# One shared SBUF row buffer for features and product slots, with store chunks that grow tile by tile into the rows of finished tiles

A Trainium2 kernel in raw Bass, reviewed for correctness before it was run.

## The reference

~~~python
import numpy as np
import jax
import jax.numpy as jnp
def _softmax(x, axis=-1):
    return jax.nn.softmax(x, axis=axis)
def _gelu(x):
    return jax.nn.gelu(x, approximate=True)
def _silu(x):
    return jax.nn.silu(x)
def _sigmoid(x):
    return jax.nn.sigmoid(x)
def _layernorm(x, axis=-1, eps=1e-05):
    m = jnp.mean(x, axis=axis, keepdims=True)
    v = jnp.var(x, axis=axis, keepdims=True)
    return (x - m) / jnp.sqrt(v + eps)
def _scatter_add(tgt, idx, src, axis=0):
    return tgt.at[idx].add(src)
def _segment_sum(src, seg, n):
    return jax.ops.segment_sum(src, seg, n)
kernel_name = 'mk_rec_standalone_d1_rec_r8_252215'
def setup_inputs(seed: int=0):
    np.random.seed(seed)
    _w = jnp.asarray
    def _rec_inputs():
        import jax
        import jax.numpy as jnp
        _rk = jax.random.key(seed)
        r_x = -0.000123307 + 1.00004 * jax.random.normal(jax.random.fold_in(_rk, 1), (512, 40, 128), jnp.float32)
        return r_x
    r_x = _rec_inputs()
    def _L0_rec_setup():
        import jax, jax.numpy as jnp
        import numpy as np
        NUM_FEAT = 40
        EMBED_DIM = 128
        BATCH = 256
        _I, _J = np.triu_indices(NUM_FEAT, k=1)
        PAIR_I = jnp.asarray(_I, dtype=jnp.int32)
        PAIR_J = jnp.asarray(_J, dtype=jnp.int32)
        key = jax.random.key(seed)
        k1, k2 = jax.random.split(key)
        x = jax.random.normal(k1, (BATCH, NUM_FEAT, EMBED_DIM), dtype=jnp.float32)
        W = jax.random.normal(k2, (EMBED_DIM, EMBED_DIM), dtype=jnp.float32) * (1.0 / np.sqrt(EMBED_DIM))
        return {'x': x, 'W': W}
    _L0_rec_all = _L0_rec_setup()
    _L0_rec_in = {k: v for k, v in _L0_rec_all.items() if k in ('W',)}
    del _L0_rec_all
    return {'r_x': r_x, 'L0_rec_W': _L0_rec_in['W']}
def reference(r_x, L0_rec_W):
    import jax
    import jax.numpy as jnp
    def _L0_rec_ref(x, W):
        import jax, jax.numpy as jnp
        import numpy as np
        NUM_FEAT = 40
        EMBED_DIM = 128
        BATCH = 256
        _I, _J = np.triu_indices(NUM_FEAT, k=1)
        PAIR_I = jnp.asarray(_I, dtype=jnp.int32)
        PAIR_J = jnp.asarray(_J, dtype=jnp.int32)
        proj = jnp.einsum('bnd,ed->bne', x, W)
        out = proj[:, PAIR_I, :] * proj[:, PAIR_J, :]
        return out
    y = _L0_rec_ref(r_x, L0_rec_W)
    return y
_drawn_inputs = setup_inputs
def setup_inputs(seed=0):
    import zlib
    import numpy as np
    out = dict(_drawn_inputs(seed))
    spreads = {}
    factors = {}
    for name, (base, spread) in spreads.items():
        noise = np.random.default_rng([zlib.crc32(name.encode()), seed]).standard_normal(out[name].shape)
        drawn = base * np.exp(spread * noise) if base else spread * noise
        out[name] = jnp.asarray(drawn.astype(out[name].dtype))
    for name, factor in factors.items():
        out[name] = (out[name] * factor).astype(out[name].dtype)
    return out
~~~

## The kernel before

This version passed the check below.

~~~python
import numpy as np
import concourse.bass as bass
from concourse import mybir
from contextlib import ExitStack
P = 128
FEATURES = 40
DIM = 128
PAIRS = FEATURES * (FEATURES - 1) // 2
FIRST_PAIR = [i * (FEATURES - 1) - i * (i - 1) // 2 for i in range(FEATURES)]
GROUP = 2
BANK_FEATURES = 2048 // (4 * DIM)
GROUPS = FEATURES // GROUP
FIRST_LOADS = [(36, 40), (28, 36), (0, 28)]
SLOTS = 3
CHUNK = 78
CHUNKS = PAIRS // CHUNK
assert CHUNKS * CHUNK == PAIRS
assert GROUPS * GROUP == FEATURES and GROUPS % 2 == 0 and GROUP <= BANK_FEATURES
def group_range(group):
    return FEATURES - (group + 1) * GROUP, FEATURES - group * GROUP
def group_of(i):
    return (FEATURES - 1 - i) // GROUP
def chunk_range(k):
    return PAIRS - (k + 1) * CHUNK, PAIRS - k * CHUNK
def chunk_rows(low, high):
    rows = []
    for i in reversed(range(FEATURES - 1)):
        a, b = max(low, FIRST_PAIR[i]), min(high, FIRST_PAIR[i + 1])
        if a < b:
            rows.append((i, i + 1 + a - FIRST_PAIR[i], b - a, a - low))
    return rows
def pairwise_products(nc, x, w, out):
    fp32 = mybir.dt.float32
    ALU = mybir.AluOpType
    tiles = x.shape[0] // P
    assert x.shape[0] == tiles * P and 2 <= tiles <= 4
    with ExitStack() as ctx:
        def sbuf(name, shape):
            return ctx.enter_context(nc.sbuf_tensor(name, shape, fp32))
        def psum(name, shape):
            return ctx.enter_context(nc.psum_tensor(name, shape, fp32))
        def sem(name):
            return ctx.enter_context(nc.semaphore(name))
        feats = sbuf("feats", [P, tiles, FEATURES, DIM])
        products = [sbuf(f"products{s}", [P, CHUNK, DIM]) for s in range(SLOTS)]
        x_turned = [sbuf(f"x_turned{k}", [DIM, GROUP, P]) for k in range(2)]
        w_in = sbuf("w_in", [DIM, DIM])
        w_turned = sbuf("w_turned", [DIM, DIM])
        identity = sbuf("identity", [P, P])
        turned_ps = [psum(f"turned_ps{k}", [DIM, BANK_FEATURES, P]) for k in range(2)]
        proj_ps = [psum(f"proj_ps{k}", [P, BANK_FEATURES, DIM]) for k in range(2)]
        w_ps = psum("w_ps", [DIM, DIM])
        w_loaded = sem("w_loaded")
        first_loaded = [sem(f"first_loaded{k}") for k in range(len(FIRST_LOADS))]
        tiles_loaded = sem("tiles_loaded")
        identity_zeroed = sem("identity_zeroed")
        identity_made = sem("identity_made")
        w_in_ps = sem("w_in_ps")
        w_ready = sem("w_ready")
        group_turned = sem("group_turned")
        x_turned_ready = sem("x_turned_ready")
        group_projected = sem("group_projected")
        proj_ready = sem("proj_ready")
        chunk_ready = sem("chunk_ready")
        stored = [sem(f"stored{s}") for s in range(SLOTS)]
        block = ctx.enter_context(nc.Block())
        @block.sync
        def _(sp):
            for k, (a, b) in enumerate(FIRST_LOADS):
                sp.dma_start(feats[:, 0, a:b, :], x[0:P, a:b, :]).then_inc(first_loaded[k], 16)
            for tile in range(1, tiles):
                sp.dma_start(feats[:, tile, :, :], x[tile * P:(tile + 1) * P, :, :]).then_inc(tiles_loaded, 16)
            for tile in range(tiles):
                for k in range(CHUNKS):
                    low, high = chunk_range(k)
                    c = tile * CHUNKS + k
                    sp.wait_ge(chunk_ready, c + 1)
                    sp.dma_start(out[tile * P:(tile + 1) * P, low:high, :],
                                 products[c % SLOTS][:, :, :]).then_inc(stored[c % SLOTS], 16)
            for slot in range(SLOTS):
                sp.wait_ge(stored[slot], 16 * len(range(slot, tiles * CHUNKS, SLOTS)))
        @block.gpsimd
        def _(pool):
            pool.memset(identity[:, :], 0.0).then_inc(identity_zeroed, 1)
            pool.wait_ge(identity_zeroed, 1)
            pool.affine_select(out=identity[:, :], in_=identity[:, :], compare_op=ALU.not_equal, fill=1.0,
                               base=0, pattern=[[-1, P]], channel_multiplier=1).then_inc(identity_made, 1)
        @block.tensor
        def _(pe):
            def turn(tile, group):
                a, b = group_range(group)
                for n in range(a, b):
                    last = pe.transpose(turned_ps[group % 2][:, n - a, :], feats[:, tile, n, :], identity[:, :])
                last.then_inc(group_turned, 1)
            def project(before, group):
                pe.wait_ge(x_turned_ready, before + (group + 1))
                if group >= 2:
                    pe.wait_ge(proj_ready, before + (group - 1))
                for k in range(GROUP):
                    last = pe.matmul(proj_ps[group % 2][:, k, :], x_turned[group % 2][:, k, :], w_turned[:, :],
                                     start=True, stop=True)
                last.then_inc(group_projected, 1)
            def last_banks_left(before):
                pe.wait_ge(proj_ready, before + GROUPS)
            pe.wait_ge(identity_made, 1)
            pe.wait_ge(w_loaded, 16)
            pe.transpose(w_ps[:, :], w_in[:, :], identity[:, :]).then_inc(w_in_ps, 1)
            starts = {group_of(b - 1): k for k, (a, b) in enumerate(FIRST_LOADS)}
            pe.wait_ge(first_loaded[0], 16)
            turn(0, 0)
            pe.wait_ge(w_ready, 1)
            for group in range(1, GROUPS):
                if group in starts:
                    pe.wait_ge(first_loaded[starts[group]], 16)
                turn(0, group)
                project(0, group - 1)
            project(0, GROUPS - 1)
            last_banks_left(0)
            pe.wait_ge(tiles_loaded, 16 * (tiles - 1))
            for tile in range(1, tiles):
                turn(tile, 0)
                for group in range(1, GROUPS):
                    turn(tile, group)
                    project(tile * GROUPS, group - 1)
                project(tile * GROUPS, GROUPS - 1)
                last_banks_left(tile * GROUPS)
        @block.scalar
        def _(act):
            act.dma_start(w_in[:, :], w).then_inc(w_loaded, 16)
            act.wait_ge(w_in_ps, 1)
            act.copy(w_turned[:, :], w_ps[:, :]).then_inc(w_ready, 1)
            def carry_turned(tile, group):
                act.wait_ge(group_turned, tile * GROUPS + group + 1)
                act.copy(x_turned[group % 2][:, :, :], turned_ps[group % 2][:, 0:GROUP, :]).then_inc(x_turned_ready, 1)
            def carry_projected(tile, group):
                a, b = group_range(group)
                act.wait_ge(group_projected, tile * GROUPS + group + 1)
                act.copy(feats[:, tile, a:b, :], proj_ps[group % 2][:, 0:GROUP, :]).then_inc(proj_ready, 1)
            for tile in range(tiles):
                carry_turned(tile, 0)
                for group in range(1, GROUPS):
                    carry_turned(tile, group)
                    carry_projected(tile, group - 1)
                carry_projected(tile, GROUPS - 1)
        @block.vector
        def _(dve):
            for tile in range(tiles):
                seen = 0
                for k in range(CHUNKS):
                    c = tile * CHUNKS + k
                    if c >= SLOTS:
                        dve.wait_ge(stored[c % SLOTS], 16 * (c // SLOTS))
                    for i, j, count, place in chunk_rows(*chunk_range(k)):
                        if group_of(i) >= seen:
                            seen = group_of(i) + 1
                            dve.wait_ge(proj_ready, tile * GROUPS + seen)
                        last = dve.tensor_tensor(
                            products[c % SLOTS][:, place:place + count, :],
                            feats[:, tile, i:i + 1, :].broadcast_to([P, count, DIM]),
                            feats[:, tile, j:j + count, :], ALU.mult)
                    last.then_inc(chunk_ready, 1)
_INS = ["r_x", "L0_rec_W"]
def kernel(**inputs):
    import concourse.bacc as _bacc
    from concourse.bass_utils import run_bass_kernel_spmd as _run
    nc = _bacc.Bacc("TRN2", target_bir_lowering=False, num_devices=1)
    arrays, args = {}, []
    for name in _INS:
        a = np.ascontiguousarray(inputs[name])
        arrays[f"in_{name}_dram"] = a
        args.append(nc.dram_tensor(f"in_{name}_dram", a.shape, mybir.dt.from_np(a.dtype), kind="ExternalInput").ap())
    shape = (inputs["r_x"].shape[0], PAIRS, DIM)
    args.append(nc.dram_tensor("out_dram", shape, mybir.dt.float32, kind="ExternalOutput").ap())
    pairwise_products(nc, *args)
    r = _run(nc, [arrays], core_ids=[0])
    return r.results[0]["out_dram"]
~~~

## The change

The change puts the four tiles' features and the three product slots into one SBUF tensor, `rows`. Once a batch tile's products are computed, its 40 feature rows become room for later product slots. Chunks therefore grow from 78 pairs in the first tile to 87, 98 and 112, and the kernel issues 34 large stores instead of 40. A module-level assertion checks that each slot stays below the live features and overlaps only chunks at least three back, which the existing `stored` waits already cover.

~~~diff
--- before.py
+++ after.py
@@ -10,19 +10,36 @@
 GROUP = 2
 BANK_FEATURES = 2048 // (4 * DIM)
 GROUPS = FEATURES // GROUP
 FIRST_LOADS = [(36, 40), (28, 36), (0, 28)]
+ROOM = 248
+ROWS = ROOM + 4 * FEATURES
 SLOTS = 3
-CHUNK = 78
-CHUNKS = PAIRS // CHUNK
-assert CHUNKS * CHUNK == PAIRS
+CHUNK = [78, 87, 98, 112]
+FIRST_ROW = [[14, 170, 92], [201, 114, 27], [230, 132, 34], [20, 256, 144]]
+CHUNKS = [-(-PAIRS // size) for size in CHUNK]
+def slots_overlap_only_old_chunks():
+    spans = [(FIRST_ROW[tile][k % SLOTS], FIRST_ROW[tile][k % SLOTS] + CHUNK[tile], tile)
+             for tile in range(len(CHUNK)) for k in range(CHUNKS[tile])]
+    for c, (a, b, tile) in enumerate(spans):
+        if a < 0 or b > ROOM + tile * FEATURES:
+            return False
+        if any(a < to and start < b for start, to, _ in spans[max(0, c - SLOTS + 1):c]):
+            return False
+    return True
+assert slots_overlap_only_old_chunks()
 assert GROUPS * GROUP == FEATURES and GROUPS % 2 == 0 and GROUP <= BANK_FEATURES
 def group_range(group):
     return FEATURES - (group + 1) * GROUP, FEATURES - group * GROUP
 def group_of(i):
     return (FEATURES - 1 - i) // GROUP
-def chunk_range(k):
-    return PAIRS - (k + 1) * CHUNK, PAIRS - k * CHUNK
+def chunk_range(tile, k):
+    return max(0, PAIRS - (k + 1) * CHUNK[tile]), PAIRS - k * CHUNK[tile]
+def chunk_number(tile, k):
+    return sum(CHUNKS[:tile]) + k
+def slot_rows(tile, k, place, count):
+    row = FIRST_ROW[tile][k % SLOTS] + place
+    return slice(row, row + count)
 def chunk_rows(low, high):
     rows = []
     for i in reversed(range(FEATURES - 1)):
         a, b = max(low, FIRST_PAIR[i]), min(high, FIRST_PAIR[i + 1])
@@ -32,18 +49,19 @@
 def pairwise_products(nc, x, w, out):
     fp32 = mybir.dt.float32
     ALU = mybir.AluOpType
     tiles = x.shape[0] // P
-    assert x.shape[0] == tiles * P and 2 <= tiles <= 4
+    assert x.shape[0] == tiles * P and tiles == len(CHUNK)
     with ExitStack() as ctx:
         def sbuf(name, shape):
             return ctx.enter_context(nc.sbuf_tensor(name, shape, fp32))
         def psum(name, shape):
             return ctx.enter_context(nc.psum_tensor(name, shape, fp32))
         def sem(name):
             return ctx.enter_context(nc.semaphore(name))
-        feats = sbuf("feats", [P, tiles, FEATURES, DIM])
-        products = [sbuf(f"products{s}", [P, CHUNK, DIM]) for s in range(SLOTS)]
+        rows = sbuf("rows", [P, ROWS, DIM])
+        def feats(tile, a, b):
+            return rows[:, ROOM + tile * FEATURES + a:ROOM + tile * FEATURES + b, :]
         x_turned = [sbuf(f"x_turned{k}", [DIM, GROUP, P]) for k in range(2)]
         w_in = sbuf("w_in", [DIM, DIM])
         w_turned = sbuf("w_turned", [DIM, DIM])
         identity = sbuf("identity", [P, P])
@@ -66,20 +84,21 @@
         block = ctx.enter_context(nc.Block())
         @block.sync
         def _(sp):
             for k, (a, b) in enumerate(FIRST_LOADS):
-                sp.dma_start(feats[:, 0, a:b, :], x[0:P, a:b, :]).then_inc(first_loaded[k], 16)
+                sp.dma_start(feats(0, a, b), x[0:P, a:b, :]).then_inc(first_loaded[k], 16)
             for tile in range(1, tiles):
-                sp.dma_start(feats[:, tile, :, :], x[tile * P:(tile + 1) * P, :, :]).then_inc(tiles_loaded, 16)
+                sp.dma_start(feats(tile, 0, FEATURES),
+                             x[tile * P:(tile + 1) * P, :, :]).then_inc(tiles_loaded, 16)
             for tile in range(tiles):
-                for k in range(CHUNKS):
-                    low, high = chunk_range(k)
-                    c = tile * CHUNKS + k
+                for k in range(CHUNKS[tile]):
+                    low, high = chunk_range(tile, k)
+                    c = chunk_number(tile, k)
                     sp.wait_ge(chunk_ready, c + 1)
                     sp.dma_start(out[tile * P:(tile + 1) * P, low:high, :],
-                                 products[c % SLOTS][:, :, :]).then_inc(stored[c % SLOTS], 16)
+                                 rows[:, slot_rows(tile, k, 0, high - low), :]).then_inc(stored[c % SLOTS], 16)
             for slot in range(SLOTS):
-                sp.wait_ge(stored[slot], 16 * len(range(slot, tiles * CHUNKS, SLOTS)))
+                sp.wait_ge(stored[slot], 16 * len(range(slot, sum(CHUNKS), SLOTS)))
         @block.gpsimd
         def _(pool):
             pool.memset(identity[:, :], 0.0).then_inc(identity_zeroed, 1)
             pool.wait_ge(identity_zeroed, 1)
@@ -89,9 +108,9 @@
         def _(pe):
             def turn(tile, group):
                 a, b = group_range(group)
                 for n in range(a, b):
-                    last = pe.transpose(turned_ps[group % 2][:, n - a, :], feats[:, tile, n, :], identity[:, :])
+                    last = pe.transpose(turned_ps[group % 2][:, n - a, :], feats(tile, n, n + 1)[:, 0, :], identity[:, :])
                 last.then_inc(group_turned, 1)
             def project(before, group):
                 pe.wait_ge(x_turned_ready, before + (group + 1))
                 if group >= 2:
@@ -134,9 +153,9 @@
                 act.copy(x_turned[group % 2][:, :, :], turned_ps[group % 2][:, 0:GROUP, :]).then_inc(x_turned_ready, 1)
             def carry_projected(tile, group):
                 a, b = group_range(group)
                 act.wait_ge(group_projected, tile * GROUPS + group + 1)
-                act.copy(feats[:, tile, a:b, :], proj_ps[group % 2][:, 0:GROUP, :]).then_inc(proj_ready, 1)
+                act.copy(feats(tile, a, b), proj_ps[group % 2][:, 0:GROUP, :]).then_inc(proj_ready, 1)
             for tile in range(tiles):
                 carry_turned(tile, 0)
                 for group in range(1, GROUPS):
                     carry_turned(tile, group)
@@ -145,20 +164,20 @@
         @block.vector
         def _(dve):
             for tile in range(tiles):
                 seen = 0
-                for k in range(CHUNKS):
-                    c = tile * CHUNKS + k
+                for k in range(CHUNKS[tile]):
+                    c = chunk_number(tile, k)
                     if c >= SLOTS:
                         dve.wait_ge(stored[c % SLOTS], 16 * (c // SLOTS))
-                    for i, j, count, place in chunk_rows(*chunk_range(k)):
+                    for i, j, count, place in chunk_rows(*chunk_range(tile, k)):
                         if group_of(i) >= seen:
                             seen = group_of(i) + 1
                             dve.wait_ge(proj_ready, tile * GROUPS + seen)
                         last = dve.tensor_tensor(
-                            products[c % SLOTS][:, place:place + count, :],
-                            feats[:, tile, i:i + 1, :].broadcast_to([P, count, DIM]),
-                            feats[:, tile, j:j + count, :], ALU.mult)
+                            rows[:, slot_rows(tile, k, place, count), :],
+                            feats(tile, i, i + 1).broadcast_to([P, count, DIM]),
+                            feats(tile, j, j + count), ALU.mult)
                     last.then_inc(chunk_ready, 1)
 _INS = ["r_x", "L0_rec_W"]
 def kernel(**inputs):
     import concourse.bacc as _bacc
~~~

## The check

The check is the build for the chip, then a run in the instruction-level simulator with its race detector on. The run must end, and the outputs must be finite and agree with the reference within bounds. The ways it can end:

A. it passes
B. a data race: two accesses to the same memory (SBUF, PSUM or DRAM) that nothing orders, a PSUM bank conflict among them
C. a semaphore race: a wait that different increments can meet, or an increment or clear that is not ordered with a wait and can change what the wait sees
D. deadlock or hang: instructions wait on each other for ever, whether the build finds the cycle, the simulator stops, or the run times out
E. NaN or inf turns up in an output or on the way
F. wrong values: finite, but they differ from the reference by more than the check allows
G. a read of memory that was never written or still holds another tile's data, or an access out of bounds
H. the build refuses the kernel: no space, an operand or instruction that the hardware rules do not allow, or a check of the builder such as low-precision accumulation
I. the chip stops the program with an error

## The review, before the run

**Slot reuse.** The chunk counts are 10, 9, 8 and 7, 34 in all. Before chunk c, DVE runs `dve.wait_ge(stored[c % SLOTS], 16 * (c // SLOTS))`. Exactly c//3 earlier chunks share that residue, so chunk c-3 has been stored. The waits for c-1 and c-2 already covered c-4 and c-5. Only the two preceding chunks may still be in flight.

The tile seams, where the placement changes, work out as follows:
- Chunk 10 takes rows 201–288. Chunks 8 and 9 hold 92–170 and 14–92.
- Chunk 11 takes 114–201, clear of chunks 9 and 10. Chunk 12 takes 27–114, clear of 10 and 11.
- Chunk 19 takes 230–328. Chunks 17 and 18 hold 114–201 and 27–114.
- Chunk 20 takes 132–230 and chunk 21 takes 34–132. Both are clear.
- Chunk 27 takes 20–132. Chunks 25 and 26 hold 230–328 and 132–230.
- Chunk 28 takes 256–368 and chunk 29 takes 144–256. Both are clear.

The placement index `k % SLOTS` differs from the semaphore index `c % SLOTS` in the second and third tiles. This is harmless, because the argument rests on chunk age and not on slot identity.

**Slots over old features.** The slot tops are 248, 288, 328 and 368, exactly `ROOM + tile * FEATURES`. No slot reaches the current or a later tile's features. Old features were loaded by DMA, read by PE, rewritten by ACT and read by DVE. DVE observed `proj_ready` at 20 per finished tile. That count orders the ACT writes and, through `group_projected`, `group_turned` and the load semaphores, the PE reads and the loads.

**Least trusted place.** The last product of chunk 9 reads features 0 and 1–39 of tile 0, rows 248–287. The first product of chunk 10 writes pair 779 at place 86, row 287. Between them stand waits for chunk 7's store and for tile 1's projection. Neither proves that chunk 9's product completed. Chunk 18 to chunk 19 repeats this, and chunk 28 follows chunk 26's reads with one chunk between.

This is write-after-read on one in-order engine. The earlier instruction streams its operands before the later one writes. The Trainium skill's page on VectorE perf modes reports stale results for same-engine read-after-write, and this is the opposite direction. The detector would have to reject same-engine write-after-read to fail here.

**Space.** `rows` is 408 × 512 = 208,896 B per partition. The two `x_turned` buffers add 2,048 B, and the weights and identity add 1,536 B. The total is 212,480 B. The Trainium skill's SBUF page gives about 208 KiB usable, which leaves a few hundred bytes. This is tight but fits unless the builder reserves more. PSUM still uses five banks.

**Semaphores.** Each `stored` semaphore has one DMA in flight, since chunk c+3 cannot be made before chunk c is stored. The final waits expect 12, 11 and 11 stores, which sum to 34. `chunk_ready` rises once per chunk, and SP waits for `c + 1` in the same order. `tiles_loaded` is awaited only at its full 48. PE and ACT never wait on DVE, so no cycle runs through them and DVE.

**Short chunks.** The last chunks hold 84, 94 and 108 pairs. `max(0, ...)` bounds the low end. Both the products and the store use `place` from zero, with exactly `high - low` rows, so nothing unwritten is stored.

**Shapes.** `feats(tile, n, n + 1)[:, 0, :]` is again [P, DIM], and the broadcast operand is still [P, 1, DIM] before expansion. The longest store run is 112 × 512 = 57,344 B, under 64 KiB. The feature rows end at 408, the end of the tensor. No product's output overlaps its own inputs.

**Values.** Pairs are taken in descending i, and `seen` restarts per tile, so every read feature has been projected. The arithmetic is unchanged fp32.

Chances: A 70%, B 16%, C 1%, D 1%, E 1%, F 2%, G 1%, H 7%, I 1%.

Forecast: A

## The result

The version failed with a data race.

~~~text
RaceCondition: Single-core race (core 0)
WRITE(rows) without proper synchronization with prior op READ(rows) which is DVE instruction #44, but this WRITE is only synchronized with DVE instructions through #41.
Prior Instruction I-1017 : DVE TensorTensor out=[dt.float32@rows_set+11776:[[52224, 128], [1, 4608]]] in=[dt.float32@rows_set+32000:[[52224, 128], [0, 36], [1, 128]], dt.float32@rows_set+32256:[[52224, 128], [1, 4608]]] op=AluOpType.mult  update:S[chunk_ready]++1
Current Instruction I-1025 : DVE TensorTensor wait:S[proj_ready]>=21 out=[dt.float32@rows_set+36736:[[52224, 128], [1, 128]]] in=[dt.float32@rows_set+41728:[[52224, 128], [1, 128]], dt.float32@rows_set+41856:[[52224, 128], [1, 128]]] op=AluOpType.mult 
~~~

## The repair

A later version passed the same check. Against the failing version:

~~~diff
--- before.py
+++ after.py
@@ -169,6 +169,8 @@
                     c = chunk_number(tile, k)
                     if c >= SLOTS:
                         dve.wait_ge(stored[c % SLOTS], 16 * (c // SLOTS))
+                    if k == 0 and tile > 0:
+                        dve.wait_ge(chunk_ready, c)
                     for i, j, count, place in chunk_rows(*chunk_range(tile, k)):
                         if group_of(i) >= seen:
                             seen = group_of(i) + 1
~~~

## Why

**The two accesses.** A row of `rows` is 128 elements, so the tool's offsets divide into rows.

- The prior read writes its output at 11776, which is row 92. It reads from 32000 (row 250) and from 32256 (row 252) for 4608 elements, or 36 rows. With `ROOM = 248`, these are features 2 and 4–39 of tile 0.
- Row 92 is `FIRST_ROW[0][2]`. Chunk 8 covers pairs 78–155, and its last entry in `chunk_rows` is i = 2, j = 4, count 36, place 0. The prior instruction is therefore the last product of chunk 8.
- The current write goes to 36736, which is row 287, from rows 326 and 327. These are features 38 and 39 of tile 1, so it is pair 779. It sits at place 86 of chunk 10, whose slot starts at row 201. Row 287 is also feature 39 of tile 0, the last row the earlier product reads.

**Why nothing orders them.** Before chunk 10, DVE runs `dve.wait_ge(stored[c % SLOTS], 16 * (c // SLOTS))`, which is `stored[1]` at 48, the store of chunk 7. SP issued that store after `chunk_ready` reached 8, so it proves the DVE products through chunk 7.

Tile 0 makes 47 products: 39 values of i plus nine chunk boundaries, less the one at pair 702 that falls on a row start. Chunks 8 and 9 have three each, so chunk 7 ends at product 41 and chunk 8 at product 44. Those are the tool's "through #41" and "#44".

The other wait, `proj_ready` at 21, comes from ACT. ACT and PE wait on nothing that DVE increments, so it adds no knowledge of DVE. The checker does not accept program order on DVE as ordering for this pair.

**Where the change brought it in.** Before, DVE read `feats` and wrote `products`, which were separate tensors, so it never overwrote its own operands. Now both are `rows`. `slots_overlap_only_old_chunks` compares slots with slots. Against features it only tests `b > ROOM + tile * FEATURES`, so a finished tile's features count as free from the next tile's first chunk. The `stored` waits lag by three chunks, so they leave the last two chunks of the finished tile unproved.

The same gap stands at chunk 19, whose `stored` wait reaches chunk 16. It also stands at chunk 28, whose wait reaches chunk 25 while chunk 26 still belongs to tile 2. The failing run reported only the first seam.

**The repair.** `if k == 0 and tile > 0:` with `dve.wait_ge(chunk_ready, c)` waits at c = 10, 19 and 27. `chunk_ready` rises on the last product of each chunk, so the count c means every product of the earlier tiles has completed. On DVE, a tile's features are read by that tile's products alone, and PE's reads are already ordered through `proj_ready`, so one wait per seam is enough here. The wait before chunk 27 also serves chunk 28.

It is a true completion wait, so it cures the missing order and does not merely silence the check. It cannot deadlock, because the increments come from earlier DVE instructions. The repair touches nothing else: the layout, chunk sizes and store waits stay as they were.

**Not settled.** Products 43, 46 and 47 also read row 287, and the output does not say why the tool named 44.

## On a chip

Not shown either way. The Trainium skill's page on VectorE perf modes measures stale results for a same-engine read after a write with no semaphore, but nothing shown measures a write after an earlier read. From the code, the two reported instructions have chunk 9's three products between them, so harm from that pair looks unlikely; the closest reader, chunk 9's last product, directly precedes the write among the products and is not covered by any measurement.

## The review in hindsight

The review found the place and the missing proof. It wrote that between the old tile's last reads and row 287 "stand waits for chunk 7's store and for tile 1's projection. Neither proves that chunk 9's product completed." That is the fault; the tool named chunk 8's last product, which lies in the same gap.

The step that went wrong is the dismissal: "This is write-after-read on one in-order engine. The earlier instruction streams its operands before the later one writes." It took hardware timing as an answer to a check that asks for ordering, and, though it named the condition under which the detector would object, it judged without evidence that the detector probably exempts this direction on one engine.

The code offered no support for that. In the passing version DVE read `feats` and wrote the separate `products` tensors, so its pass never tested the case. `last.then_inc(chunk_ready, 1)` was already there to supply the order, yet DVE did not wait on it. The review gave B 16% and forecast A.

The statement that the placement index is harmless because the argument rests on chunk age covers slots against slots. For slots over features, the age of the last read is what counts, and at the seam it is one or two chunks.

## What to carry to other kernels

When two tensors are merged so that an engine may write where it earlier read, list the same-engine write-after-read pairs and find a completion wait for each; this run shows that the race detector does not take program order on VectorE as enough for such a pair. Work out which instruction the existing waits prove complete: here a wait on the store of chunk c-3 proves the products through c-3 and no later. Check an overlap assertion for the readers it leaves out, and do not count a pass of the unmerged version as evidence for the merged one.
